# A change to a kernel

A Trainium2 kernel in raw Bass. Each change is traced through the code before it is run; then its result is given, and at the end why.

## The inputs

The reference program's inputs, by name, type and shape:

~~~text
L0_attn_a_hidden_states: float32 [16, 512, 128]
L0_attn_a_c_attn_w: float32 [128, 384]
L0_attn_a_c_attn_b: float32 [384]
L0_attn_a_c_proj_w: float32 [128, 128]
L0_attn_a_c_proj_b: float32 [128]
L0_attn_b_Wq: float32 [128, 128]
L0_attn_b_bq: float32 [128]
L0_attn_b_Wk: float32 [128, 128]
L0_attn_b_bk: float32 [128]
L0_attn_b_Wv: float32 [128, 128]
L0_attn_b_bv: float32 [128]
L0_attn_b_Wo: float32 [128, 128]
L0_attn_b_bo: float32 [128]
L0_ffn_w1_w: float32 [512, 128]
L0_ffn_w1_s: float32 [512]
L0_ffn_w2_w: float32 [512, 128]
L0_ffn_w2_s: float32 [512]
L0_ffn_h1_w: float32 [512, 512]
L0_ffn_h1_s: float32 [512]
L0_ffn_h2_w: float32 [512, 512]
L0_ffn_h2_s: float32 [512]
L0_ffn_w3_w: float32 [128, 512]
L0_ffn_w3_s: float32 [128]
~~~

## The kernel

This version passes the check below. Parts that the changes do not touch are left out, as marked.

~~~python
from contextlib import ExitStack
import concourse.bass as bass
import numpy as np
from concourse import mybir
F32 = mybir.dt.float32
F32R = mybir.dt.float32r
I32 = mybir.dt.int32
BF16 = mybir.dt.bfloat16
ALU = mybir.AluOpType
ACT = mybir.ActivationFunctionType
AX = mybir.AxisListType
P = 128
B = 16
S = 512
D = 128
H = 16
HD = D // H
T = S // P
F = 512
FT = F // P
EPS = 1e-5
FOCUS = 1.6
FOCUS_HEADS = 3
SCALE = float(HD) ** -0.5
PAIRS = H // 2
HALF = PAIRS // 2
GROUPS = H // 4
TERMS = 6
KROWS = TERMS * HD
AUG = 2
UNITS = GROUPS * T
MAXES = PAIRS * T
MASKED = -1.0e30
W_AT = {"a": 0, "b": F, "h1": 2 * F, "h2": 2 * F + FT * F, "out": 2 * F + 2 * FT * F}
W_COLS = W_AT["out"] + FT * D
W_PIECES = [("prob0", "h1", FT * F), ("prob1", "h2", FT * F), ("o_raw", "a", F), ("o_raw", "b", F), ("o_raw", "out", FT * D)]
def count(per, b, more=0):
    return per * b + more
def wait(eng, sem, value):
    if isinstance(value, int) and value <= 0:
        return
    eng.wait_ge(sem, value)
def wait_apart(eng, s, sem, value):
    if isinstance(value, int):
        wait(eng, sem, value)
        return
    eng.wait_ge(sem, value)
    eng.sem_inc(s["waited"], 1)
def program(nc, a, out):
    ctx = ExitStack()
    with ctx:
        def sb(name, shape, dt=F32):
            return ctx.enter_context(nc.sbuf_tensor(name, shape, dt))
        def sem(name):
            return ctx.enter_context(nc.semaphore(name))
        def dram(name, shape, dt):
            return nc.dram_tensor(name, shape, dt, kind="Internal").ap()
# ... lines 58 to 61 left out
        m["mask_q"] = sb("mask_q", [P, P], BF16)
        m["mask_k"] = sb("mask_k", [P, P], BF16)
        m["half"] = sb("half", [P, T])
        m["stats"] = sb("stats", [P, T, 6])
        m["mv"] = sb("mv", [P, T, 2])
        m["var"] = sb("var", [P, T])
        m["rstd"] = sb("rstd", [P, T])
        m["xhat"] = sb("xhat", [P, T, D])
        ps = [ctx.enter_context(nc.psum_tensor(f"ps{i}", [P, 512], F32)) for i in range(2)]
        m["ps_misc"], m["ps_out"] = ps
        m["ps_score"] = ctx.enter_context(nc.psum_tensor("ps_score", [P, 2, 512], F32))
        m["ps_max"] = ctx.enter_context(nc.psum_tensor("ps_max", [P, 4, 512], F32))
        m["ps_hid"], m["ps_a"], m["ps_b"] = m["ps_score"], m["ps_max"][:, 0:2], m["ps_max"][:, 2:4]
        m["focus"] = sb("focus", [P, T, FOCUS_HEADS])
        m["w_hi"] = sb("w_hi", [P, W_COLS], F32R)
        m["w_lo"] = sb("w_lo", [P, W_COLS], F32R)
        m["w_rest"] = sb("w_rest", [P, len(W_PIECES)])
        m["s_col"] = sb("s_col", [P, 4, FT])
        m["s3_row"] = sb("s3_row", [P, D])
        m["d_stack"] = dram("d_stack", (2, 2, TERMS, HD, PAIRS, S), BF16)
        m["d_nm"] = dram("d_nm", (2, 2, 2, HALF, S), BF16)
        m["d_num"] = dram("d_num", (HD, 4, GROUPS, S), F32)
        m["d_den"] = dram("d_den", (4, GROUPS, S), F32)
        m["d_rden"] = dram("d_rden", (4, GROUPS, S), F32)
        setup(nc, ctx, sem, m, a)
        for stage in (lambda sem: attention(nc, sem, m, a, "a", causal=True),
                      lambda sem: ffn(nc, sem, m, a, "fa", None),
                      lambda sem: attention(nc, sem, m, a, "b", causal=False),
                      lambda sem: ffn(nc, sem, m, a, "fb", out)):
            own = []
            stage(lambda name: own.append(nc.alloc_semaphore(name=name)) or own[-1])
            nc.all_engine_barrier()
            nc.clear_and_free_semaphores(own)
            nc.all_engine_barrier()
def setup(nc, ctx, sem, m, a):
    ready = sem("setup_ready")
    loaded = sem("setup_loaded")
    m["waited"] = sem("waited")
    m["ffn_loaded"], m["ffn_loads"] = sem("ffn_loaded"), 2 * 16
    with nc.Block() as block:
        @block.gpsimd
        def _(pool):
            pool.memset(m["ident"][:], 0.0)
            pool.memset(m["ident_b"][:], 0.0)
            pool.memset(m["mask_q"][:], 0.0)
            pool.memset(m["mask_k"][:], 0.0).then_inc(ready, 1)
            pool.wait_ge(ready, 1)
            for name in ("ident", "ident_b"):
                pool.affine_select(out=m[name][:], in_=m[name][:], compare_op=ALU.not_equal, fill=1.0,
                                   base=0, pattern=[[-1, P]], channel_multiplier=1)
            pool.affine_select(out=m["mask_q"][:], in_=m["mask_q"][:], compare_op=ALU.is_ge, fill=MASKED,
                               base=0, pattern=[[1, P]], channel_multiplier=-1)
            pool.affine_select(out=m["mask_k"][:], in_=m["mask_k"][:], compare_op=ALU.is_ge, fill=MASKED,
                               base=0, pattern=[[-1, P]], channel_multiplier=1).then_inc(ready, 1)
            pool.wait_ge(ready, 2)
        @block.vector
        def _(dve):
            dve.memset(m["half"][:], -0.5)
        @block.sync
        def _(sp):
            sp.dma_start(m["s_col"][:], a["s_col"]).then_inc(m["ffn_loaded"], 16)
            sp.dma_start(m["s3_row"][:], a["s3"].partition_broadcast(P)).then_inc(m["ffn_loaded"], 16)
            for lo, hi in ((0, 4), (4, 8), (8, 12), (12, 16)):
                sp.dma_start(m["x"][:, lo:hi], a["x"][lo:hi].rearrange("b (t p) d -> p b t d", p=P))\
                    .then_inc(loaded, 16)
            sp.wait_ge(loaded, 64)
def norm_stats(dve, m, s, b, first=None):
    wait(dve, s["xhat"], b)
    if first is not None:
        first()
    for t in range(T):
        last = dve.bn_stats(m["stats"][:, t], m["x"][:, b, t, :])
    last.then_inc(s["stats"], 1)
    wait_apart(dve, s, s["stats"], b + 1)
    for t in range(T):
        last = dve.bn_aggr(m["mv"][:, t], m["stats"][:, t])
    last.then_inc(s["mv"], 1)
def norm_rstd(pool, m, s, b):
    wait_apart(pool, s, s["mv"], b + 1)
    pool.tensor_scalar(m["var"][:], m["mv"][:, :, 1], EPS, None, ALU.add).then_inc(s["var"], 1)
    pool.wait_ge(s["var"], b + 1)
    wait(pool, s["xhat"], b)
    pool.tensor_tensor(m["rstd"][:], m["var"][:], m["half"][:], ALU.pow).then_inc(s["rstd"], 1)
def norm_apply(dve, m, s, b):
    dve.wait_ge(s["rstd"], b + 1)
    wait(dve, s["xT_ps"], b)
    for t in range(T):
        last = dve.tensor_scalar(m["xhat"][:, t, :], m["x"][:, b, t, :], m["mv"][:, t, 0:1],
                                 m["rstd"][:, t:t + 1], ALU.subtract, ALU.mult)
    last.then_inc(s["xhat"], 1)
def attention(nc, sem, m, a, tag, causal):
    w = a[tag]
    rotary = not causal
    names = ("loads", "w_raw", "w_hi", "w_lo", "w_rest", "k_ones", "focus", "ones", "stats", "mv", "var", "rstd", "xhat", "biased", "xT_ps", "xT", "q_ps", "q_main", "qr_ps",
             "q_turn", "q", "k_ps", "k_main", "kr_ps", "k_turn", "k", "v_ps", "v", "v_aug", "qh", "qr", "qm", "parts", "stored_q", "stored_k",
             "half0", "half1", "max_ps", "max", "nmh", "nm", "nm_ps0", "nm_ps1", "nm_row0", "nm_row1",
             "nm_out", "aug0", "aug1", "score", "prob", "pv", "o_raw", "o_out", "den", "rden", "rden_out",
             "o_in", "r_in", "oT", "proj", "resid")
    s = {n: sem(f"{tag}_{n}") for n in names}
    s["waited"] = m["waited"]
    own = ExitStack()
    def sb(name, shape, dt=F32):
        return own.enter_context(nc.sbuf_tensor(f"{tag}_{name}", shape, dt))
    m["xT"] = sb("xT", [P, S])
    m["weights"] = sb("weights", [P, 16, P])
    m["bias_col"] = sb("bias_col", [P, 4])
    m["bias_row"] = sb("bias_row", [P, 2, D])
    m["rope"] = sb("rope", [P, 4, S])
    m["stack_q"] = [sb(f"stack_q{c}", [P, PAIRS, S], BF16) for c in range(2)]
    m["stack_k"] = [sb(f"stack_k{c}", [P, PAIRS, S], BF16) for c in range(2)]
    m["v_aug"] = [sb(f"v_aug{c}", [P, T, H, 32]) for c in range(2)]
    m["v"] = sb("v", [P, T, D])
    m["qf"] = sb("qf", [P, 2, S])
    m["turned"] = sb("turned", [P, S])
    m["rest"] = sb("rest", [P, S])
    m["parts"] = sb("parts", [P, 2, 3, S], BF16)
    m["prob"] = [sb(f"prob{c}", [P, 4, S]) for c in range(2)]
    m["negmax"] = sb("negmax", [P, T, 2, PAIRS])
    m["nm_parts"] = sb("nm_parts", [P, T, 2, 2, 2, HALF], BF16)
    m["nm_rows"] = sb("nm_rows", [2 * 2 * HALF, 2, S], BF16)
    m["o_raw"] = sb("o_raw", [P, GROUPS, S])
    m["den"] = sb("den", [P, H * S // P])
    m["rden"] = sb("rden", [P, H * S // P])
# ... lines 185 to 187 left out
    W_Q, W_K, W_V, W_QR, W_KR, W_O = range(6)
    def width(j):
        return P * j if causal else 0
    def pipeline(eng, step):
        for n in range(4):
            step(n, n % 2)
        with eng.Fori(2, B // 2) as i:
            step(2 * i, 0)
            step(2 * i + 1, 1)
        for n in range(B, B + 3):
            step(n, n % 2)
    def on(n, lag):
        return not isinstance(n, int) or 0 <= n - lag < B
# ... lines 201 to 216 left out
    def raw(i):
        place, name, cols = W_PIECES[i]
        k = cols // (D if name == "out" else F)
        if place == "o_raw":
            at = cols * (i - 2)
            return m["o_raw"][:].rearrange("p g t -> p (g t)")[:, at:at + cols].rearrange("p (k f) -> p k f", k=k)
        return m["prob"][i][:]
    with own, nc.Block() as block:
        @block.sync
        def _(sp):
            sp.dma_start(m["weights"][:, 0:6, :], w["w"].rearrange("n k m -> k n m")).then_inc(s["loads"], 16)
            sp.dma_start(m["bias_col"][:], w["bias_col"]).then_inc(s["loads"], 16)
            for i, name in enumerate(("bias_v", "bias_o")):
                sp.dma_start(m["bias_row"][:, i, :], w[name].partition_broadcast(P)).then_inc(s["loads"], 16)
            if rotary:
                sp.dma_start(m["rope"][:], w["rope"].rearrange("n p t -> p n t")).then_inc(s["loads"], 16)
            else:
                sp.dma_start(m["focus"][:], a["focus"]).then_inc(s["focus"], 16)
            def aug(n, h, b, c):
                wait_apart(sp, s, s[f"nm_row{h}"], b + 1)
                sp.dma_start(m["d_nm"][h].rearrange("o c p t -> (o c p) t"), m["nm_rows"][:, h, :])\
                    .then_inc(s["nm_out"], 16)
                wait_apart(sp, s, s["nm_out"], count(32, b, 16 * (h + 1)))
                for o in range(2):
                    sp.dma_start(m["stack_q"][c][64 * o + KROWS:64 * o + KROWS + AUG, HALF * h:HALF * (h + 1), :],
                                 m["d_nm"][h, o]).then_inc(s[f"aug{h}"], 16)
            def step(n, c):
                if isinstance(n, int) and n == 0:
                    sp.wait_ge(s["k_ones"], 1)
                if on(n, 2):
                    aug(n, 1, n - 2, c)
                if on(n, 3):
                    b = n - 3
                    wait_apart(sp, s, s["o_raw"], count(GROUPS, b, GROUPS))
                    for g in range(4):
                        sp.dma_start(m["d_num"][:, g], m["o_raw"][32 * g:32 * g + HD]).then_inc(s["o_out"], 16)
                        sp.dma_start(m["d_den"][g:g + 1], m["o_raw"][32 * g + HD:32 * g + HD + 1])\
                            .then_inc(s["o_out"], 16)
                    wait_apart(sp, s, s["o_out"], count(128, b, 128))
                    wait_apart(sp, s, s["rden"], b)
                    sp.dma_start(m["den"][:], m["d_den"].rearrange("g h (c t) -> (g h c) t", c=P // H))\
                        .then_inc(s["den"], 16)
                    wait_apart(sp, s, s["oT"], b)
                    sp.dma_start(m["o_num"][:], m["d_num"].rearrange("d g h t -> (d g h) t")).then_inc(s["o_in"], 16)
                    wait_apart(sp, s, s["rden"], b + 1)
                    sp.dma_start(m["d_rden"].rearrange("g h (c t) -> (g h c) t", c=P // H), m["rden"][:])\
                        .then_inc(s["rden_out"], 16)
                    wait_apart(sp, s, s["rden_out"], count(16, b, 16))
                    for d in range(HD):
                        sp.dma_start(m["o_rden"][H * d:H * (d + 1), :], m["d_rden"].rearrange("g h t -> (g h) t"))\
                            .then_inc(s["r_in"], 16)
                if on(n, 0):
                    b = n
                    for i, name in enumerate(("stored_q", "stored_k")):
                        wait_apart(sp, s, s["parts"], count(2, b, i + 1))
                        wait_apart(sp, s, s["half0"], count(64, b))
                        wait_apart(sp, s, s["half1"], count(64, b))
                        for o in range(2):
                            parts = m["parts"][64 * o:64 * (o + 1), i]
                            rows = m["d_stack"][i, o].rearrange("t d p n -> (d p) t n")
                            if i == 0:
                                for part, lo, hi in ((0, 0, 3), (1, 3, 5), (2, 5, 6)):
                                    sp.dma_start(rows[:, lo:hi],
                                                 parts[:, part:part + 1].broadcast_to([64, hi - lo, S]))\
                                        .then_inc(s[name], 16)
                            else:
                                for lo, hi in ((0, 3), (3, 5), (5, 6)):
                                    sp.dma_start(rows[:, lo:hi], parts[:, 0:hi - lo]).then_inc(s[name], 16)
                    wait_apart(sp, s, s["stored_q"], count(96, b, 96))
                    wait_apart(sp, s, s["stored_k"], count(96, b, 96))
                for h in range(2):
                    if on(n, 0):
                        b = n
                        wait_apart(sp, s, s["score"], count(4 * UNITS, b - 2, 2 * UNITS * (h + 1)))
                        for i, stack in enumerate((m["stack_q"][c], m["stack_k"][c])):
                            for o in range(2):
                                src = m["d_stack"][i, o].rearrange("t d p n -> (t d) p n")
                                sp.dma_start(stack[64 * o:64 * o + KROWS, HALF * h:HALF * (h + 1), :],
                                             src[:, HALF * h:HALF * (h + 1), :]).then_inc(s[f"half{h}"], 16)
                    if h == 0 and on(n, 1):
                        aug(n, 0, n - 1, 1 - c)
            if causal:
                for i, (place, name, cols) in enumerate(W_PIECES):
                    sp.dma_start(raw(i), a["w_" + name].rearrange("(k p) f -> p k f", p=P))\
                        .then_inc(s["w_raw"], 16)
            pipeline(sp, step)
        @block.gpsimd
        def _(pool):
            for c in range(2):
                last = pool.memset(m["v_aug"][c][:], 1.0)
            last.then_inc(s["ones"], 1)
            pool.wait_ge(s["loads"], 80 if rotary else 64)
            def step(n, c):
                if on(n, 2):
                    negated_max_parts(n - 2, 1)
                if on(n, 0):
                    b = n
                    norm_rstd(pool, m, s, b)
                    pool.wait_ge(s["xhat"], b + 1)
                    bias = m["bias_row"][:, 1:2, :].broadcast_to([P, T, D])
                    pool.tensor_tensor(m["x"][:, b], m["x"][:, b], bias, ALU.add).then_inc(s["biased"], 1)
                    for i, name in enumerate(("q", "k")):
                        pool.wait_ge(s[name], b + 1)
                        wait_apart(pool, s, s["stored_q" if i == 0 else "stored_k"], count(96, b))
                        full, part = m["qf"][:, i], m["parts"][:, i]
                        pool.tensor_copy(part[:, 0], full).then_inc(s["qh"], 1)
                        pool.wait_ge(s["qh"], count(2, b, i + 1))
                        pool.tensor_tensor(m["rest"][:], full, part[:, 0], ALU.subtract).then_inc(s["qr"], 1)
                        wait_apart(pool, s, s["qr"], count(2, b, i + 1))
                        pool.tensor_copy(part[:, 1], m["rest"][:]).then_inc(s["qm"], 1)
                        pool.wait_ge(s["qm"], count(2, b, i + 1))
                        pool.tensor_tensor(part[:, 2], m["rest"][:], part[:, 1], ALU.subtract).then_inc(s["parts"], 1)
                if on(n, 1):
                    negated_max_parts(n - 1, 0)
                if on(n, 3):
                    b = n - 3
                    pool.wait_ge(s["o_in"], count(16, b, 16))
                    pool.wait_ge(s["r_in"], count(16 * HD, b, 16 * HD))
                    wait(pool, s["proj"], b)
                    pool.tensor_tensor(m["oT"][:], m["o_num"][:], m["o_rden"][:], ALU.mult).then_inc(s["oT"], 1)
                if on(n, 0):
                    b = n
                    pool.wait_ge(s["v"], b + 1)
                    wait_apart(pool, s, s["pv"], count(UNITS, b - 1))
                    to, v = m["v_aug"][c], m["v"][:].rearrange("p t (h d) -> p t h d", h=H)
                    lo = FOCUS_HEADS if causal else 0
                    if causal:
                        pool.tensor_tensor(to[:, :, 0:lo, 0:HD], v[:, :, 0:lo], to[:, :, 0:lo, HD:2 * HD], ALU.mult)
                    pool.tensor_copy(to[:, :, lo:H, 0:HD], v[:, :, lo:H]).then_inc(s["v_aug"], 1)
            def negated_max_parts(b, h):
                pool.wait_ge(s["max"], count(MAXES, b, MAXES // 2 * (h + 1)))
                wait_apart(pool, s, s[f"nm_ps{h}"], b)
                full = m["negmax"][:, :, :, HALF * h:HALF * (h + 1)]
                parts = m["nm_parts"][:, :, h]
                pool.tensor_copy(parts[:, :, :, 0], full).then_inc(s["nmh"], 1)
                pool.wait_ge(s["nmh"], count(2, b, h + 1))
                pool.tensor_tensor(parts[:, :, :, 1], full, parts[:, :, :, 0], ALU.subtract).then_inc(s["nm"], 1)
            if causal:
                pool.wait_ge(s["focus"], 16)
                pool.wait_ge(s["ones"], 1)
                for c in range(2):
                    last = pool.tensor_copy(m["v_aug"][c][:, :, 0:FOCUS_HEADS, :],
                                            m["focus"][:].rearrange("p t (h o) -> p t h o", o=1)
                                            .broadcast_to([P, T, FOCUS_HEADS, 32]))
                last.then_inc(s["ones"], 1)
                pool.wait_ge(s["ones"], 2)
            pipeline(pool, step)
        @block.vector
        def _(dve):
            for c in range(2):
                for o in range(2):
                    last = dve.memset(m["stack_k"][c][64 * o + 32:64 * o + 64, :, :], 1.0)
            last.then_inc(s["k_ones"], 1)
            dve.wait_ge(s["loads"], 80 if rotary else 64)
            def split_weights():
                dve.wait_ge(s["w_raw"], 16 * len(W_PIECES))
                for i, (_, name, cols) in enumerate(W_PIECES):
                    at = slice(W_AT[name], W_AT[name] + cols)
                    full = raw(i).rearrange("p k f -> p (k f)")
                    dve.tensor_copy(m["w_hi"][:, at], full).then_inc(s["w_hi"], 1)
                    dve.wait_ge(s["w_hi"], i + 1)
                    dve.tensor_tensor(m["w_lo"][:, at], full, m["w_hi"][:, at].bitcast(F32), ALU.subtract)\
                        .then_inc(s["w_lo"], 1)
                    dve.wait_ge(s["w_lo"], i + 1)
                    dve.tensor_reduce(m["w_rest"][:, i:i + 1], m["w_lo"][:, at].bitcast(F32), AX.X, ALU.max,
                                      apply_absolute_value=True).then_inc(s["w_rest"], 1)
            def project(b, name, i):
                if not rotary:
                    dve.wait_ge(s[f"{name}_ps"], b + 1)
                    wait(dve, s["parts"], count(2, b, i - 1))
                    dve.tensor_scalar(m["qf"][:, i], m["ps_misc"][:], m["bias_col"][:, i:i + 1],
                                      1.0 if i else SCALE, ALU.add, ALU.mult).then_inc(s[name], 1)
                    return
                dve.wait_ge(s[f"{name}_ps"], b + 1)
# ... lines 391 to 394 left out
            def turn(b, name, i):
                dve.wait_ge(s[f"{name}r_ps"], b + 1)
                dve.scalar_tensor_tensor(out=m["turned"][:], in0=m["ps_misc"][:],
                                         scalar=m["bias_col"][:, 2 + i:3 + i], in1=m["rope"][:, 2 * i + 1],
                                         op0=ALU.add, op1=ALU.mult).then_inc(s[f"{name}_turn"], 1)
                dve.wait_ge(s[f"{name}_turn"], b + 1)
                dve.wait_ge(s[f"{name}_main"], b + 1)
                dve.tensor_tensor(m["qf"][:, i], m["qf"][:, i], m["turned"][:], ALU.add).then_inc(s[name], 1)
            def max_of(b, k):
# ... lines 404 to 408 left out
                dve.tensor_reduce(m["negmax"][:, t, :, p], m["ps_max"][:, 2 * (k % 2):2 * (k % 2) + 2, 0:keys],
                                  AX.X, ALU.max, negate=True).then_inc(s["max"], 1)
            def step(n, c):
                for u in range(UNITS):
                    if on(n, 0):
                        if u == 0:
                            norm_stats(dve, m, s, n)
                        if u == 1:
                            norm_apply(dve, m, s, n)
                        if u == SLOT["q"] + 1:
                            project(n, "q", 0)
                        if u == SLOT["k"] + 1:
                            project(n, "k", 1)
                        if rotary and u == SLOT["qr"] + 1:
                            turn(n, "q", 0)
                        if rotary and u == SLOT["kr"] + 1:
                            turn(n, "k", 1)
                        if u == SLOT["v"] + 1:
                            dve.wait_ge(s["v_ps"], n + 1)
                            wait(dve, s["v_aug"], n)
                            dve.tensor_tensor(m["v"][:], m["ps_misc"][:].rearrange("p (t d) -> p t d", t=T),
                                              m["bias_row"][:, 0:1, :].broadcast_to([P, T, D]), ALU.add)\
                                .then_inc(s["v"], 1)
                    if on(n, 3):
                        b = n - 3
                        if u == 5:
                            dve.wait_ge(s["den"], count(16, b, 16))
                            wait(dve, s["rden_out"], count(16, b))
                            dve.reciprocal(m["rden"][:], m["den"][:]).then_inc(s["rden"], 1)
                        if u == SLOT["proj"] + 1:
                            dve.wait_ge(s["proj"], b + 1)
                            dve.wait_ge(s["biased"], b + 1)
                            dve.tensor_tensor(m["x"][:, b], m["ps_misc"][:].rearrange("p (t d) -> p t d", t=T),
                                              m["x"][:, b], ALU.add).then_inc(s["resid"], 1)
                    if on(n, 1):
                        max_of(n - 1, 2 * u)
                        max_of(n - 1, 2 * u + 1)
                if causal and isinstance(n, int) and n == 0:
                    split_weights()
            pipeline(dve, step)
        @block.scalar
        def _(act):
            def nm_row(b, h):
                act.wait_ge(s[f"nm_ps{h}"], b + 1)
                wait(act, s["nm_out"], count(32, b - 1, 16 * (h + 1)))
                act.activation(m["nm_rows"][:, h, :], m["ps_misc"][0:16, 0:S // 2].bitcast(BF16), ACT.Copy)\
                    .then_inc(s[f"nm_row{h}"], 1)
            def group_out(b, G):
                act.wait_ge(s["pv"], count(UNITS, b, T * (G + 1)))
                wait(act, s["o_out"], count(128, b))
                act.activation(m["o_raw"][:, G], m["ps_out"][:], ACT.Copy).then_inc(s["o_raw"], 1)
            def step(n, c):
                if causal and isinstance(n, int) and n == 2:
                    act.wait_ge(s["w_rest"], len(W_PIECES))
                for u in range(UNITS):
                    if u == SLOT["nm1"] + 1 and on(n, 2):
                        nm_row(n - 2, 1)
                    if u == SLOT["nm0"] + 1 and on(n, 1):
                        nm_row(n - 1, 0)
                    if u == SLOT["xT"] + 1 and on(n, 0):
                        act.wait_ge(s["xT_ps"], n + 1)
                        wait(act, s["v_ps"], n)
                        act.activation(m["xT"][:], m["ps_misc"][:], ACT.Copy).then_inc(s["xT"], 1)
                    for g in range(4):
                        if g == 2 and u == 1 and on(n, 3):
                            group_out(n - 3, GROUPS - 1)
                        if not on(n, 2):
                            continue
                        b = n - 2
                        if g == 2 and u % T == 1 and u > T:
                            group_out(b, u // T - 1)
                        if g == 0:
                            wait(act, s["pv"], count(UNITS, b, u - 1))
                        act.wait_ge(s["score"], count(4 * UNITS, b, 4 * u + g + 1))
                        lo = width(u % T)
                        act.activation(m["prob"][u % 2][:, g, lo:S], m["ps_score"][:, g % 2, 0:S - lo], ACT.Exp)\
                            .then_inc(s["prob"], 1)
            pipeline(act, step)
        @block.tensor
        def _(pe):
            pe.wait_ge(s["loads"], 80 if rotary else 64)
            def score(b, c, u, g):
                G, j = u // T, u % T
                p, o = 2 * G + g // 2, g % 2
                if g == 0 and u % (UNITS // 2) == 0:
                    h = u // (UNITS // 2)
                    pe.wait_ge(s[f"half{h}"], count(64, b, 64))
                    pe.wait_ge(s[f"aug{h}"], count(32, b, 32))
                wait(pe, s["prob"], count(4 * UNITS, b, 4 * u + g - 1))
                lo, rows = width(j), slice(64 * o, 64 * o + KROWS + AUG)
                last = pe.matmul(m["ps_score"][:, g % 2, 0:S - lo], m["stack_k"][c][rows, p, P * j:P * (j + 1)],
                                 m["stack_q"][c][rows, p, lo:S], start=True, stop=True)
                if causal:
                    last = pe.matmul(m["ps_score"][:, g % 2, 0:P], m["mask_k"][:], m["ident_b"][:],
                                     start=False, stop=True, skip_group_check=True)
                last.then_inc(s["score"], 1)
            def maxes(b, c, k):
                p, t = k // T, k % T
                if k % (MAXES // 2) == 0:
                    pe.wait_ge(s[f"half{k // (MAXES // 2)}"], count(64, b, 64))
                wait(pe, s["max"], count(MAXES, b, k - 1))
                keys = P * (t + 1) if causal else S
                for o in range(2):
                    rows = slice(64 * o, 64 * o + KROWS)
                    to = m["ps_max"][:, 2 * (k % 2) + o]
                    last = pe.matmul(to[:, 0:keys], m["stack_q"][c][rows, p, P * t:P * (t + 1)],
                                     m["stack_k"][c][rows, p, 0:keys], start=True, stop=True)
                if causal:
                    for o in range(2):
                        last = pe.matmul(m["ps_max"][:, 2 * (k % 2) + o, keys - P:keys], m["mask_q"][:],
                                         m["ident_b"][:], start=False, stop=True, skip_group_check=True)
                last.then_inc(s["max_ps"], 1)
            def weigh(b, c, u):
                G, j = u // T, u % T
                if u == 0:
                    pe.wait_ge(s["v_aug"], b + 1)
                if j == 0:
                    wait(pe, s["o_raw"], count(GROUPS, b, G))
                pe.wait_ge(s["prob"], count(4 * UNITS, b, 4 * u + 4))
                lo = width(j)
                for g in range(4):
                    last = pe.matmul(m["ps_out"][32 * g:32 * g + 32, lo:S], m["v_aug"][c][:, j, 4 * G + g, :],
                                     m["prob"][u % 2][:, g, lo:S], start=(j == 0), stop=(j == T - 1),
                                     skip_group_check=True)
                last.then_inc(s["pv"], 1)
            def turn_maxima(n, b, h):
                pe.wait_ge(s["nm"], count(2, b, h + 1))
                misc_free(pe, n, f"nm_row{h}")
                for t in range(T):
                    last = pe.transpose(m["ps_misc"][0:16, P // 2 * t:P // 2 * (t + 1)].bitcast(BF16),
                                        m["nm_parts"][:, t, h].rearrange("p a b c -> p (a b c)"), m["ident_b"][:])
                last.then_inc(s[f"nm_ps{h}"], 1)
            def linear(n, name, which, done):
                misc_free(pe, n, name)
                pe.wait_ge(s["xT"], n + 1)
                pe.matmul(m["ps_misc"][:], m["weights"][:, which], m["xT"][:], start=True, stop=True)\
                    .then_inc(s[done], 1)
            def misc_work(n, u):
                if u == SLOT["nm1"] and on(n, 2):
                    turn_maxima(n, n - 2, 1)
                if u == SLOT["nm0"] and on(n, 1):
                    turn_maxima(n, n - 1, 0)
                if u == SLOT["proj"] and on(n, 3):
                    pe.wait_ge(s["oT"], n - 3 + 1)
                    misc_free(pe, n, "resid")
                    for t in range(T):
                        last = pe.matmul(m["ps_misc"][:, P * t:P * (t + 1)], m["oT"][:, P * t:P * (t + 1)],
                                         m["weights"][:, W_O], start=True, stop=True)
                    last.then_inc(s["proj"], 1)
                if not on(n, 0):
                    return
                if u == SLOT["xT"]:
                    pe.wait_ge(s["xhat"], n + 1)
                    misc_free(pe, n, "xT")
                    for t in range(T):
                        last = pe.transpose(m["ps_misc"][:, P * t:P * (t + 1)], m["xhat"][:, t, :], m["ident"][:])
                    last.then_inc(s["xT_ps"], 1)
                if u == SLOT["q"]:
                    linear(n, "q_main" if rotary else "q", W_Q, "q_ps")
# ... lines 568 to 573 left out
                if u == SLOT["v"]:
                    misc_free(pe, n, "v")
                    for t in range(T):
                        last = pe.matmul(m["ps_misc"][:, P * t:P * (t + 1)], m["xT"][:, P * t:P * (t + 1)],
                                         m["weights"][:, W_V], start=True, stop=True)
                    last.then_inc(s["v_ps"], 1)
            def step(n, c):
                for u in range(UNITS):
                    if on(n, 2):
                        score(n - 2, c, u, 0)
                    if on(n, 1):
                        maxes(n - 1, 1 - c, 2 * u)
                    if on(n, 2):
                        score(n - 2, c, u, 1)
                    if u == 0 and on(n, 3):
                        weigh(n - 3, 1 - c, UNITS - 1)
                    if u > 0 and on(n, 2):
                        weigh(n - 2, c, u - 1)
                    if on(n, 2):
                        score(n - 2, c, u, 2)
                    if on(n, 1):
                        maxes(n - 1, 1 - c, 2 * u + 1)
                    if on(n, 2):
                        score(n - 2, c, u, 3)
                    misc_work(n, u)
            pipeline(pe, step)
SLOT = {"nm1": 1, "xT": 2, "q": 3, "qr": 4, "k": 5, "kr": 6, "v": 7, "nm0": 9, "proj": 13}
def ffn(nc, sem, m, a, tag, out):
# ... lines 602 to 606 left out
    with ExitStack() as own:
        def sb(name, shape, dt=F32):
            return own.enter_context(nc.sbuf_tensor(f"{tag}_{name}", shape, dt))
        xT = sb("xT", [P, 2, S], F32R)
# ... lines 611 to 616 left out
        w_hi, w_lo = m["w_hi"], m["w_lo"]
        def pipeline(eng, step):
            for n in range(3):
                step(n)
            with eng.Fori(3, B - 1) as n:
                step(n)
            for n in range(B - 1, B + 2):
                step(n)
        def on(n, lag):
            return not isinstance(n, int) or 0 <= n - lag < B
        with nc.Block() as block:
            @block.sync
            def _(sp):
                def step(n):
                    if on(n, 2):
                        wait_apart(sp, s, s["resid"], n - 1)
                        sp.dma_start(out[n - 2].rearrange("(t p) d -> p t d", p=P), m["x"][:, n - 2])\
                            .then_inc(s["stored"], 16)
                if out is not None:
                    pipeline(sp, step)
                    sp.wait_ge(s["stored"], 16 * B)
            @block.gpsimd
            def _(pool):
                def low(b, k):
                    for f in range(FT):
                        pool.wait_ge(s[f"h{k}_hi"], count(FT, b, f + 1))
                        pool.tensor_tensor(h[k][:, 1, f], hf[k][:, f % 2], h[k][:, 0, f], ALU.subtract)\
                            .then_inc(s[f"h{k}"], 1)
                def step(n):
                    if on(n, 1):
                        low(n - 1, 2)
                    if on(n, -1):
                        norm_rstd(pool, m, s, n + 1)
                    if on(n, 1):
                        low(n - 1, 3)
                norm_rstd(pool, m, s, 0)
                pipeline(pool, step)
            @block.vector
            def _(dve):
                dve.wait_ge(m["ffn_loaded"], m["ffn_loads"])
                dve.tensor_scalar(s_half[:], m["s_col"][:, 0], 0.5, None, ALU.mult).then_inc(s["halved"], 1)
                dve.wait_ge(s["halved"], 1)
                dve.tensor_tensor(s_gate[:], s_half[:], m["s_col"][:, 1], ALU.mult)
                dve.tensor_reduce(flags[:], m["w_rest"][:], AX.X, ALU.max).then_inc(s["halved"], 1)
                dve.wait_ge(s["flag"], 1)
                dve.tensor_reduce(flag_f[:], m["ps_misc"][0:1, 0:P], AX.X, ALU.max).then_inc(s["halved"], 1)
                dve.wait_ge(s["halved"], 3)
                dve.tensor_scalar(flag[:], flag_f[:], 0.0, None, ALU.is_gt).then_inc(s["halved"], 1)
                norm_stats(dve, m, s, 0)
                norm_apply(dve, m, s, 0)
                def gated(n, f):
                    dve.wait_ge(s["tanh"], count(FT, n, f + 1))
                    dve.scalar_tensor_tensor(out=ut[:, f % 2], in0=tanh[:, f % 2], scalar=1.0,
                                             in1=m["ps_a"][:, f % 2], op0=ALU.add, op1=ALU.mult)\
                        .then_inc(s["ut"], 1)
                    dve.wait_ge(s["ut"], count(FT, n, f + 1))
                    dve.wait_ge(s["b_ps"], count(FT, n, f + 1))
                    dve.scalar_tensor_tensor(out=h1f[:, f % 2], in0=m["ps_b"][:, f % 2],
                                             scalar=s_gate[:, f:f + 1], in1=ut[:, f % 2],
                                             op0=ALU.mult, op1=ALU.mult).then_inc(s["h1f"], 1)
                    dve.wait_ge(s["h1f"], count(FT, n, f + 1))
                    if f == 0:
                        wait(dve, s["l2_ps"], count(FT, n))
                    dve.tensor_copy(h[1][:, 0, f], h1f[:, f % 2]).then_inc(s["h1_hi"], 1)
                    dve.wait_ge(s["h1_hi"], count(FT, n, f + 1))
                    dve.tensor_tensor(h[1][:, 1, f], h1f[:, f % 2], h[1][:, 0, f], ALU.subtract)\
                        .then_inc(s["h1"], 1)
                def step(n):
                    if on(n, 0):
                        dve.wait_ge(s["xT_hi"], n + 1)
                        dve.tensor_tensor(xT[:, 1], m["ps_misc"][:], xT[:, 0], ALU.subtract).then_inc(s["xT"], 1)
                    if on(n, 2):
                        b = n - 2
                        wait(dve, s["resid"], b)
                        dve.wait_ge(s["y_ps"], b + 1)
                        dve.tensor_tensor(y[:], m["ps_out"][:].rearrange("p (t d) -> p t d", t=T),
                                          m["s3_row"][:].rearrange("p (o d) -> p o d", o=1)
                                          .broadcast_to([P, T, D]), ALU.mult).then_inc(s["y"], 1)
                        dve.wait_ge(s["y"], b + 1)
                        dve.tensor_tensor(m["x"][:, b], y[:], m["x"][:, b], ALU.add).then_inc(s["resid"], 1)
                    if on(n, -1):
                        norm_stats(dve, m, s, n + 1)
                    if on(n, 0):
                        gated(n, 0)
                        gated(n, 1)
                    if on(n, -1):
                        norm_apply(dve, m, s, n + 1)
                    if on(n, 0):
                        gated(n, 2)
                        gated(n, 3)
                pipeline(dve, step)
            @block.scalar
            def _(act):
                act.wait_ge(s["halved"], 2)
                def gelu(b, k, reader):
                    for f in range(FT):
                        act.wait_ge(s[f"l{k}_ps"], count(FT, b, f + 1))
                        wait(act, s[f"h{k}"], count(FT, b, f - 1))
                        act.activation(hf[k][:, f % 2], m["ps_hid"][:, f % 2], ACT.Gelu,
                                       scale=m["s_col"][:, k, f:f + 1]).then_inc(s[f"h{k}f"], 1)
                        act.wait_ge(s[f"h{k}f"], count(FT, b, f + 1))
                        if f == 0:
                            wait(act, s[reader], b if reader == "y_ps" else count(FT, b))
                        act.activation(h[k][:, 0, f], hf[k][:, f % 2], ACT.Copy).then_inc(s[f"h{k}_hi"], 1)
                def gate(n, f):
                    act.wait_ge(s["a_ps"], count(FT, n, f + 1))
                    wait(act, s["ut"], count(FT, n, f - 1))
                    act.activation(tanh[:, f % 2], m["ps_a"][:, f % 2], ACT.Tanh, scale=s_half[:, f:f + 1])\
                        .then_inc(s["tanh"], 1)
                def step(n):
                    if on(n, 0):
                        act.wait_ge(s["xT_ps"], n + 1)
                        wait(act, s["b_ps"], count(FT, n))
                        act.activation(xT[:, 0], m["ps_misc"][:], ACT.Copy).then_inc(s["xT_hi"], 1)
                    if on(n, 1):
                        gelu(n - 1, 2, "l3_ps")
                    if on(n, 0):
                        gate(n, 0)
                        gate(n, 1)
                    if on(n, 1):
                        gelu(n - 1, 3, "y_ps")
                    if on(n, 0):
                        gate(n, 2)
                        gate(n, 3)
                pipeline(act, step)
            @block.tensor
            def _(pe):
# ... lines 744 to 748 left out
                def program_of(whole):
                    weights = (w_hi, w_lo) if whole else (w_hi,)
                    def product(to, cols, moving, first, last):
                        pairs = [(w, part) for w in weights for part in range(2)]
                        for i, (w, part) in enumerate(pairs):
# ... lines 754 to 766 left out
                    def gates(n, f):
                        for name, done, reader in (("a", "a_ps", "ut"), ("b", "b_ps", "h1f")):
                            wait(pe, s[reader], count(FT, n, f - 1))
                            at = W_AT[name] + P * f
                            product(m[f"ps_{name}"][:, f % 2], slice(at, at + P), lambda part: xT[:, part],
                                    True, True).then_inc(s[done], 1)
                    def step(n):
                        b = n - 1
                        if on(n, 0):
                            pe.wait_ge(s["xhat"], n + 1)
                            wait(pe, s["xT"], n)
                            for t in range(T):
                                mm = pe.transpose(m["ps_misc"][:, P * t:P * (t + 1)], m["xhat"][:, t, :],
                                                  m["ident"][:])
                            mm.then_inc(s["xT_ps"], 1)
                        if on(n, 2):
                            wait(pe, s["y"], n - 2)
                            for i in range(FT):
                                pe.wait_ge(s["h3"], count(FT, n - 2, i + 1))
                            for t in range(T):
                                for i in range(FT):
                                    pairs = [(w, part) for w in weights for part in range(2)]
                                    for q, (w, part) in enumerate(pairs):
                                        mm = pe.matmul(m["ps_out"][:, P * t:P * (t + 1)],
                                                       h[3][:, part, i, P * t:P * (t + 1)],
                                                       w[:, W_AT["out"] + D * i:W_AT["out"] + D * (i + 1)],
                                                       start=(i == 0 and q == 0),
                                                       stop=(i == FT - 1 and q == len(pairs) - 1))
                            mm.then_inc(s["y_ps"], 1)
                        if on(n, 1):
                            layer(b, 2, lambda f: wait(pe, s["h3f"], count(FT, b, f - 2)) if f < 2
                                  else pe.wait_ge(s["h2f"], count(FT, b, f - 1)))
                        if on(n, 0):
                            pe.wait_ge(s["xT"], n + 1)
                            gates(n, 0)
                            gates(n, 1)
                        if on(n, 1):
                            layer(b, 3, lambda f: pe.wait_ge(s["h2f"], count(FT, b, f + 3)) if f < 2
                                  else pe.wait_ge(s["h3f"], count(FT, b, f - 1)))
                        if on(n, 0):
                            gates(n, 2)
                            gates(n, 3)
# ... lines 809 to 832 left out
def turned_feature(f):
    return f ^ 1
# ... lines 835 to 854 left out
def kernel(**inputs):
# ... lines 856 to 859 left out
    a = {k[3:]: nc.dram_tensor(k, v.shape, mybir.dt.from_np(v.dtype), kind="ExternalInput").ap()
# ... lines 861 to 864 left out
    out = nc.dram_tensor("out", (B, S, D), F32, kind="ExternalOutput").ap()
# ... lines 866 to 869 left out
~~~

## The check

Each version is built for the chip and then run in the instruction-level simulator with its race detector on. The run must end, and the outputs must be finite and agree with the reference within bounds. A version can fail by a data race, a semaphore race, a deadlock, NaN or inf, wrong values, a read of memory that it has not written, or a refusal by the build. The simulator fills memory that was never written with NaN and refuses most reads of bytes that still belong to an earlier tile.

## Change 1, to the kernel above

~~~diff
--- before.py
+++ after.py
@@ -27,6 +27,7 @@
 GROUPS = H // 4
 TERMS = 6
 KROWS = TERMS * HD
+AUG_AT = 2 * KROWS
 AUG = 2
 UNITS = GROUPS * T
 MAXES = PAIRS * T
@@ -71,6 +72,8 @@
         m["ps_misc"], m["ps_out"] = ps
         m["ps_score"] = ctx.enter_context(nc.psum_tensor("ps_score", [P, 2, 512], F32))
         m["ps_max"] = ctx.enter_context(nc.psum_tensor("ps_max", [P, 4, 512], F32))
+        m["stack_k"] = [sb(f"stack_k{c}", [P, 2, PAIRS, S], BF16) for c in range(2)]
+        m["aug_ones"] = sb("aug_ones", [P, 2, S], BF16)
         m["ps_hid"], m["ps_a"], m["ps_b"] = m["ps_score"], m["ps_max"][:, 0:2], m["ps_max"][:, 2:4]
         m["focus"] = sb("focus", [P, T, FOCUS_HEADS])
         m["w_hi"] = sb("w_hi", [P, W_COLS], F32R)
@@ -96,27 +99,47 @@
 def setup(nc, ctx, sem, m, a):
     ready = sem("setup_ready")
     loaded = sem("setup_loaded")
+    zeroed = sem("setup_zeroed")
     m["waited"] = sem("waited")
     m["ffn_loaded"], m["ffn_loads"] = sem("ffn_loaded"), 2 * 16
     with nc.Block() as block:
         @block.gpsimd
         def _(pool):
             pool.memset(m["ident"][:], 0.0)
+            pool.memset(m["aug_ones"][:], 0.0)
             pool.memset(m["ident_b"][:], 0.0)
             pool.memset(m["mask_q"][:], 0.0)
             pool.memset(m["mask_k"][:], 0.0).then_inc(ready, 1)
             pool.wait_ge(ready, 1)
             for name in ("ident", "ident_b"):
-                pool.affine_select(out=m[name][:], in_=m[name][:], compare_op=ALU.not_equal, fill=1.0,
-                                   base=0, pattern=[[-1, P]], channel_multiplier=1)
+                last = pool.affine_select(out=m[name][:], in_=m[name][:], compare_op=ALU.not_equal, fill=1.0,
+                                          base=0, pattern=[[-1, P]], channel_multiplier=1)
+            last.then_inc(ready, 1)
+            for o, (base, step) in enumerate(((-AUG, 1), (AUG - 1, -1))):
+                rows = m["aug_ones"][AUG_AT:AUG_AT + 2 * AUG, o]
+                pool.wait_ge(ready, 2 + o)
+                pool.affine_select(out=rows, in_=rows, compare_op=ALU.is_ge, fill=1.0, base=base,
+                                   pattern=[[0, S]], channel_multiplier=step).then_inc(ready, 1)
+            pool.wait_ge(ready, 4)
             pool.affine_select(out=m["mask_q"][:], in_=m["mask_q"][:], compare_op=ALU.is_ge, fill=MASKED,
                                base=0, pattern=[[1, P]], channel_multiplier=-1)
             pool.affine_select(out=m["mask_k"][:], in_=m["mask_k"][:], compare_op=ALU.is_ge, fill=MASKED,
                                base=0, pattern=[[-1, P]], channel_multiplier=1).then_inc(ready, 1)
-            pool.wait_ge(ready, 2)
+            pool.wait_ge(ready, 5)
         @block.vector
         def _(dve):
             dve.memset(m["half"][:], -0.5)
+            dve.memset(m["ps_out"][:], 0.0)
+            for c in range(2):
+                last = dve.memset(m["stack_k"][c][:], 0.0)
+            last.then_inc(zeroed, 1)
+            dve.wait_ge(zeroed, 1)
+            dve.wait_ge(ready, 4)
+            for c in range(2):
+                for o in range(2):
+                    rows = slice(AUG_AT, AUG_AT + 2 * AUG)
+                    dve.tensor_copy(m["stack_k"][c][rows, o],
+                                    m["aug_ones"][rows, o:o + 1].broadcast_to([2 * AUG, PAIRS, S]))
         @block.sync
         def _(sp):
             sp.dma_start(m["s_col"][:], a["s_col"]).then_inc(m["ffn_loaded"], 16)
@@ -152,7 +175,7 @@
 def attention(nc, sem, m, a, tag, causal):
     w = a[tag]
     rotary = not causal
-    names = ("loads", "w_raw", "w_hi", "w_lo", "w_rest", "k_ones", "focus", "ones", "stats", "mv", "var", "rstd", "xhat", "biased", "xT_ps", "xT", "q_ps", "q_main", "qr_ps",
+    names = ("loads", "w_raw", "w_hi", "w_lo", "w_rest", "focus", "ones", "stats", "mv", "var", "rstd", "xhat", "biased", "xT_ps", "xT", "q_ps", "q_main", "qr_ps",
              "q_turn", "q", "k_ps", "k_main", "kr_ps", "k_turn", "k", "v_ps", "v", "v_aug", "qh", "qr", "qm", "parts", "stored_q", "stored_k",
              "half0", "half1", "max_ps", "max", "nmh", "nm", "nm_ps0", "nm_ps1", "nm_row0", "nm_row1",
              "nm_out", "aug0", "aug1", "score", "prob", "pv", "o_raw", "o_out", "den", "rden", "rden_out",
@@ -163,13 +186,12 @@
     def sb(name, shape, dt=F32):
         return own.enter_context(nc.sbuf_tensor(f"{tag}_{name}", shape, dt))
     m["xT"] = sb("xT", [P, S])
-    m["weights"] = sb("weights", [P, 16, P])
+    m["weights"] = sb("weights", [P, 6, P])
     m["bias_col"] = sb("bias_col", [P, 4])
     m["bias_row"] = sb("bias_row", [P, 2, D])
     m["rope"] = sb("rope", [P, 4, S])
     m["stack_q"] = [sb(f"stack_q{c}", [P, PAIRS, S], BF16) for c in range(2)]
-    m["stack_k"] = [sb(f"stack_k{c}", [P, PAIRS, S], BF16) for c in range(2)]
-    m["v_aug"] = [sb(f"v_aug{c}", [P, T, H, 32]) for c in range(2)]
+    m["v_aug"] = [sb(f"v_aug{c}", [P, T, H, HD + 1]) for c in range(2)]
     m["v"] = sb("v", [P, T, D])
     m["qf"] = sb("qf", [P, 2, S])
     m["turned"] = sb("turned", [P, S])
@@ -238,11 +260,10 @@
                     .then_inc(s["nm_out"], 16)
                 wait_apart(sp, s, s["nm_out"], count(32, b, 16 * (h + 1)))
                 for o in range(2):
-                    sp.dma_start(m["stack_q"][c][64 * o + KROWS:64 * o + KROWS + AUG, HALF * h:HALF * (h + 1), :],
+                    at = AUG_AT + AUG * o
+                    sp.dma_start(m["stack_q"][c][at:at + AUG, HALF * h:HALF * (h + 1), :],
                                  m["d_nm"][h, o]).then_inc(s[f"aug{h}"], 16)
             def step(n, c):
-                if isinstance(n, int) and n == 0:
-                    sp.wait_ge(s["k_ones"], 1)
                 if on(n, 2):
                     aug(n, 1, n - 2, c)
                 if on(n, 3):
@@ -288,11 +309,14 @@
                     if on(n, 0):
                         b = n
                         wait_apart(sp, s, s["score"], count(4 * UNITS, b - 2, 2 * UNITS * (h + 1)))
-                        for i, stack in enumerate((m["stack_q"][c], m["stack_k"][c])):
-                            for o in range(2):
-                                src = m["d_stack"][i, o].rearrange("t d p n -> (t d) p n")
-                                sp.dma_start(stack[64 * o:64 * o + KROWS, HALF * h:HALF * (h + 1), :],
-                                             src[:, HALF * h:HALF * (h + 1), :]).then_inc(s[f"half{h}"], 16)
+                        pairs = slice(HALF * h, HALF * (h + 1))
+                        for o in range(2):
+                            q, k = (m["d_stack"][i, o].rearrange("t d p n -> (t d) p n") for i in range(2))
+                            rows = slice(KROWS * o, KROWS * (o + 1))
+                            sp.dma_start(m["stack_q"][c][rows, pairs, :], q[:, pairs, :])\
+                                .then_inc(s[f"half{h}"], 16)
+                            sp.dma_start(m["stack_k"][c][rows, o, pairs, :], k[:, pairs, :])\
+                                .then_inc(s[f"half{h}"], 16)
                     if h == 0 and on(n, 1):
                         aug(n, 0, n - 1, 1 - c)
             if causal:
@@ -341,7 +365,8 @@
                     to, v = m["v_aug"][c], m["v"][:].rearrange("p t (h d) -> p t h d", h=H)
                     lo = FOCUS_HEADS if causal else 0
                     if causal:
-                        pool.tensor_tensor(to[:, :, 0:lo, 0:HD], v[:, :, 0:lo], to[:, :, 0:lo, HD:2 * HD], ALU.mult)
+                        pool.tensor_tensor(to[:, :, 0:lo, 0:HD], v[:, :, 0:lo],
+                                           to[:, :, 0:lo, HD:HD + 1].broadcast_to([P, T, lo, HD]), ALU.mult)
                     pool.tensor_copy(to[:, :, lo:H, 0:HD], v[:, :, lo:H]).then_inc(s["v_aug"], 1)
             def negated_max_parts(b, h):
                 pool.wait_ge(s["max"], count(MAXES, b, MAXES // 2 * (h + 1)))
@@ -357,16 +382,12 @@
                 for c in range(2):
                     last = pool.tensor_copy(m["v_aug"][c][:, :, 0:FOCUS_HEADS, :],
                                             m["focus"][:].rearrange("p t (h o) -> p t h o", o=1)
-                                            .broadcast_to([P, T, FOCUS_HEADS, 32]))
+                                            .broadcast_to([P, T, FOCUS_HEADS, HD + 1]))
                 last.then_inc(s["ones"], 1)
                 pool.wait_ge(s["ones"], 2)
             pipeline(pool, step)
         @block.vector
         def _(dve):
-            for c in range(2):
-                for o in range(2):
-                    last = dve.memset(m["stack_k"][c][64 * o + 32:64 * o + 64, :, :], 1.0)
-            last.then_inc(s["k_ones"], 1)
             dve.wait_ge(s["loads"], 80 if rotary else 64)
             def split_weights():
                 dve.wait_ge(s["w_raw"], 16 * len(W_PIECES))
@@ -495,8 +516,8 @@
                     pe.wait_ge(s[f"half{h}"], count(64, b, 64))
                     pe.wait_ge(s[f"aug{h}"], count(32, b, 32))
                 wait(pe, s["prob"], count(4 * UNITS, b, 4 * u + g - 1))
-                lo, rows = width(j), slice(64 * o, 64 * o + KROWS + AUG)
-                last = pe.matmul(m["ps_score"][:, g % 2, 0:S - lo], m["stack_k"][c][rows, p, P * j:P * (j + 1)],
+                lo, rows = width(j), slice(0, AUG_AT + 2 * AUG)
+                last = pe.matmul(m["ps_score"][:, g % 2, 0:S - lo], m["stack_k"][c][rows, o, p, P * j:P * (j + 1)],
                                  m["stack_q"][c][rows, p, lo:S], start=True, stop=True)
                 if causal:
                     last = pe.matmul(m["ps_score"][:, g % 2, 0:P], m["mask_k"][:], m["ident_b"][:],
@@ -509,10 +530,10 @@
                 wait(pe, s["max"], count(MAXES, b, k - 1))
                 keys = P * (t + 1) if causal else S
                 for o in range(2):
-                    rows = slice(64 * o, 64 * o + KROWS)
+                    rows = slice(0, AUG_AT)
                     to = m["ps_max"][:, 2 * (k % 2) + o]
                     last = pe.matmul(to[:, 0:keys], m["stack_q"][c][rows, p, P * t:P * (t + 1)],
-                                     m["stack_k"][c][rows, p, 0:keys], start=True, stop=True)
+                                     m["stack_k"][c][rows, o, p, 0:keys], start=True, stop=True)
                 if causal:
                     for o in range(2):
                         last = pe.matmul(m["ps_max"][:, 2 * (k % 2) + o, keys - P:keys], m["mask_q"][:],
@@ -527,7 +548,7 @@
                 pe.wait_ge(s["prob"], count(4 * UNITS, b, 4 * u + 4))
                 lo = width(j)
                 for g in range(4):
-                    last = pe.matmul(m["ps_out"][32 * g:32 * g + 32, lo:S], m["v_aug"][c][:, j, 4 * G + g, :],
+                    last = pe.matmul(m["ps_out"][32 * g:32 * g + HD + 1, lo:S], m["v_aug"][c][:, j, 4 * G + g, :],
                                      m["prob"][u % 2][:, g, lo:S], start=(j == 0), stop=(j == T - 1),
                                      skip_group_check=True)
                 last.then_inc(s["pv"], 1)
~~~

### Trace

1. The diff in order.
- Constants: `AUG_AT = 2 * KROWS`. With HD = 128/16 = 8 and KROWS = 48, AUG_AT = 96.
- `program`: `stack_k` moves out of `attention` and becomes two `[P, 2, PAIRS, S]` bf16 tensors; `aug_ones` `[P, 2, S]` bf16 is new.
- `setup`, gpsimd: one memset of `aug_ones`, two selects on its rows 96:100, and `ready` now reaches 5.
- `setup`, vector: memsets of `ps_out` and of both `stack_k`, semaphore `zeroed`, four copies into rows 96:100.
- `attention`: `k_ones` goes; `weights` shrinks to 6 blocks; `v_aug` shrinks from 32 to 9 columns.
- sync: `aug` goes to rows 96 + 2o; half loads go to rows 48o of `stack_q` and of `stack_k[c][:, o]`.
- gpsimd: the focus factor becomes a broadcast of column 8.
- vector: the memset of ones goes.
- tensor: scores contract 100 rows, maxes 96, weigh writes 9 partitions per group.

2. `ready`. The `mask_k` memset raises it to 1. The `aug_ones` memset stands earlier in the same queue, and each Q7 core works through its share in order, so value 1 means every core has finished it. The two identity selects raise it to 2 through `last.then_inc(ready, 1)`. For o = 0, `pool.wait_ge(ready, 2 + o)` waits 2 and the select gives 3; for o = 1 it waits 3 and gives 4. Then `wait_ge(ready, 4)`, the masks, 5, and `wait_ge(ready, 5)`. All increments come from one engine and each is preceded by a wait for its predecessor, so no wait can be met by a wrong increment. The vector engine's `wait_ge(ready, 4)` needs both selects; a late look that sees 5 is harmless.

3. What do the selects write? The identity build shows the convention: the element is kept where the comparison holds, else the fill goes in. Counting channels from the start of the view, o = 0 gives p − 2 = −2, −1, 0, 1: rows 96, 97 become 1, rows 98, 99 stay 0. For o = 1, 1 − p = 1, 0, −1, −2: rows 96, 97 stay 0, rows 98, 99 become 1. Were the channel counted absolutely, o = 0 would give 94 to 97 and write no ones. The Trainium skill does not say which applies. The bases −AUG and AUG − 1 only make sense relative to the view; this remains a small risk.

4. Vector setup. `stack_k` memsets cover all 128 partitions; `last.then_inc(zeroed, 1)` then `wait_ge(zeroed, 1)` orders the overwrite at rows 96:100. The source `[4, 1, 512]` broadcasts to `[4, 8, 512]`, matching the destination `[4, PAIRS, S]`. Both start at partition 96, and there is only one tensor input, so the two-input quadrant hazard does not arise. The `ps_out` memset is fp32, a legal 4-byte write to PSUM by VectorE.

5. The last copies raise no semaphore. Can PE read rows 96:100 early? A score waits on `half{h}`, whose DMA waits `stored_q`, then `parts`, then Pool's `wait_ge(s[name], b + 1)`, which the vector engine raises in `project` (rotary: `turn`). The vector queue is strict FIFO and that producer follows the setup copies by many instructions, with semaphore waits such as `stats` and `rstd` between. That chain also orders the DMA writes of rows 0:96 after the memsets, and `weigh` after the `ps_out` memset. Closed.

6. Row layout of the score. `stack_q` rows 0:48 hold o = 0, 48:96 hold o = 1, 96:98 the maximum parts for o = 0, 98:100 those for o = 1. For `stack_k[c][:, 0]`, rows 0:48 are keys, 48:96 zeros, 96:98 ones, 98:100 zeros. The product is head 0's score plus its two maximum parts. For o = 1 the pattern mirrors. The zeros survive, because loads write only `rows = slice(KROWS * o, KROWS * (o + 1))` at index o, and no other printed line after setup writes `stack_k`; it is a tensor of `program`, not reallocated by the FFN.

7. Zero times NaN: has every row of `stack_q` been written before a read? `score` waits `half{h}` ≥ 64(b+1), which is four DMAs of 16, both o included, and `aug{h}` ≥ 32(b+1), which is two of 16. So all 100 rows of pairs 4h to 4h+3 are present. At u = 0, p = 0, 1; at u = 7, G = 1 and p = 2, 3; at u = 8 the h = 1 waits come, p = 4. `maxes` reads rows 0:96 and waits `half` at k = 0 (p 0 to 3) and k = 16. The unselected head's rows are thus written whenever the zeros meet them.

8. Reuse of `stack[c]`. At b = 2, h = 0 the load waits `score` ≥ 32, so the eight units using pairs 0:4 of b = 0 have finished; h = 1 waits 64. At b = 15 the base is 64·13, same parity. Maxima of b − 2 were issued in the step before on the same PE queue, and matmuls complete in program order. `aug(b, h)` follows `nm_row{h}`, hence the maxima of b, hence those loads and the older scores; the partitions it writes (96:100) are outside what maxima read. No new overlap.

9. `k_ones` removal: the increment, SP's wait and the name all go. The rows it initialised are now covered by step 4. The stage barriers separate the two attentions' use.

10. `v_aug`. Columns 0:8 hold v, column 8 is 1 or the focus value. Pool reads `to[:, :, 0:lo, HD:HD + 1]` and writes 0:HD, disjoint; each partition stays on its own core. The source shape becomes `[P, T, 3, 8]`, matching v. The prior memset and focus copies are awaited through `ones` ≥ 2. The stationary slice is 128 × 9 fp32, legal.

11. `weigh` writes partitions 32g to 32g+8 (start 0/32/64/96). The j = 0 matmul has lo = 0 and start set, so it covers all 512 columns; later ones add at lo = 128j in causal mode. Per the Trainium skill's PSUM page the bits go by quadrant and data outside the output is untouched, and the four groups lie in different quadrants. `group_out` still copies all of `ps_out`, rows 32g+9 onwards included: first from the setup memset, in stage b from FFN products, finite. Those rows of `o_raw` go nowhere: the DMAs take 32g:32g+8 and 32g+8.

12. `weights`: the load takes `0:6` and indices run 0 to 5. Within range.

13. Space. Attention changes by +16384 (`stack_k`) + 2048 (`aug_ones`) − 5120 (`weights`) − 11776 (`v_aug`) = +1536 bytes. Known persistent tensors total about 117 KB including the 32 KiB of x and new 34816; attention's own about 85.5 KB with three 2 KiB tensors for the output. That is about 202300 against about 208 KiB. In the FFN 34816 bytes are added persistently; its own declarations are partly left out, and its visible use suggests roughly 76 KB, about 193 KB in all. PSUM is unchanged at 8 banks. It fits.

14. Weighing. No fault was found. The riskiest new access is the 100-row contraction across both heads' rows, closed by the `half{h}` and `aug{h}` waits together with the setup memset and `zeroed`. The residual doubt is the channel origin of the selects at partition 96, which would give wrong values. The forecast is a pass.

Verdict before the run: it passes the check (chance of passing: 84 in 100).

### Result

The version passed the check.

## Why change 1 passed

A near version failed with a data race:

~~~text
RaceCondition: Serialization hazard (Pool instruction with Q7 core 6 reading SBUF partitions 96-111 then Pool instruction with Q7 core 0 reading SBUF partitions 96-111): the earlier instruction is Pool instruction #12 and engine Pool is only synchronized with Pool instructions through #9 when the current instruction issues; two Q7 cores both reading, or both writing, the same 16 SBUF partitions at the same time can corrupt data and hang the Pool engine (seen on trn2 hardware). Make the Pool engine wait for the earlier instruction's completion before it issues the current one.
Earlier instruction:
[cut]
~~~

From that version to this one:

~~~diff
--- before.py
+++ after.py
@@ -113,15 +113,18 @@
             pool.wait_ge(ready, 1)
             for name in ("ident", "ident_b"):
-                pool.affine_select(out=m[name][:], in_=m[name][:], compare_op=ALU.not_equal, fill=1.0,
-                                   base=0, pattern=[[-1, P]], channel_multiplier=1)
+                last = pool.affine_select(out=m[name][:], in_=m[name][:], compare_op=ALU.not_equal, fill=1.0,
+                                          base=0, pattern=[[-1, P]], channel_multiplier=1)
+            last.then_inc(ready, 1)
             for o, (base, step) in enumerate(((-AUG, 1), (AUG - 1, -1))):
                 rows = m["aug_ones"][AUG_AT:AUG_AT + 2 * AUG, o]
+                pool.wait_ge(ready, 2 + o)
                 pool.affine_select(out=rows, in_=rows, compare_op=ALU.is_ge, fill=1.0, base=base,
-                                   pattern=[[0, S]], channel_multiplier=step)
+                                   pattern=[[0, S]], channel_multiplier=step).then_inc(ready, 1)
+            pool.wait_ge(ready, 4)
             pool.affine_select(out=m["mask_q"][:], in_=m["mask_q"][:], compare_op=ALU.is_ge, fill=MASKED,
                                base=0, pattern=[[1, P]], channel_multiplier=-1)
             pool.affine_select(out=m["mask_k"][:], in_=m["mask_k"][:], compare_op=ALU.is_ge, fill=MASKED,
                                base=0, pattern=[[-1, P]], channel_multiplier=1).then_inc(ready, 1)
-            pool.wait_ge(ready, 2)
+            pool.wait_ge(ready, 5)
         @block.vector
         def _(dve):
@@ -132,5 +135,5 @@
             last.then_inc(zeroed, 1)
             dve.wait_ge(zeroed, 1)
-            dve.wait_ge(ready, 2)
+            dve.wait_ge(ready, 4)
             for c in range(2):
                 for o in range(2):
~~~

The easiest break is in setup on the Pool queue. The selects on `m["aug_ones"][AUG_AT:AUG_AT + 2 * AUG, o]` start at partition 96, so Q7 core 0 serves partitions 96-111. The identity and mask selects start at partition 0, so core 6 serves them there. Pool program order does not order one core against another; the Trainium skill's GPSIMD page says consecutive Pool instructions are no barrier. The rule about two cores both reading the same 16 partitions comes from the message.

The near version's message names core 6 reading 96-111, then core 0 reading 96-111, with Pool synchronised only through #9. The pair is likely `ident_b`'s select and the o = 0 select; the message does not name the lines. There nothing stood between them.

Here `last.then_inc(ready, 1)` follows the identity selects and `pool.wait_ge(ready, 2 + o)` holds the o = 0 select until 2. In the other direction, `pool.wait_ge(ready, 4)` keeps the `mask_q` select, core 6 again, behind the o = 1 select. The wait for 3 separates two selects that both use core 0. The `aug_ones` memset is covered by `wait_ge(ready, 1)`. The kernel before the change had no Pool instruction in setup starting off partition 0, so each core met only its own work. A run with only one of these waits is not shown.

On a chip. No chip run of this version is shown, and a pass in the simulator leaves that open.

The trace in hindsight. Step 2 decided it: it counted `ready` from 1 to 5 and found every wait in place. It treated them as semaphore hygiene and never asked which Q7 core serves a view starting at 96, so the real risk was closed without being named; step 14 put the risk in the 100-row contraction instead.

Too strong: step 14, a wrong channel origin "would give wrong values". With an absolute origin the o = 0 rows would get no ones and the o = 1 rows all four, so each score would lose or gain a per-query constant, which cancels between numerator and denominator unless exp overflows or underflows. The pass therefore does not strictly settle the origin.

The recounted 1536 and 34816 bytes hold. Step 13's three output tensors and its FFN total rested on left-out lines; the build accepting it settles the space.

To carry over. When a Pool instruction on a view starting off partition 0 is put among full-height Pool instructions, work out which Q7 core serves each 16-partition group and check for a completion wait on both sides, even where the two touch different tensors.
